# A change to a kernel

A Trainium2 kernel in raw Bass for eight cores. Each change is traced through the code before it is run; then its result is given, and at the end why.

## The inputs

The reference program's inputs, by name, type and shape, before any split over the cores:

~~~text
L0_attn_x: float32 [8, 2048, 1024]
L0_attn_W_kv: float32 [1024, 256]
L0_attn_g_kv: float32 [256]
L0_attn_W_kdec: float32 [256, 1024]
L0_attn_W_vdec: float32 [256, 1024]
L0_attn_W_q: float32 [1024, 512]
L0_attn_W_qdec: float32 [512, 1024]
L0_attn_W_krope: float32 [1024, 512]
L0_attn_W_qrope: float32 [512, 512]
L0_attn_W_o: float32 [1024, 1024]
L0_ffn_gate_w: float32 [8, 1024]
L0_ffn_beta: float32 [8]
L0_ffn_gate_proj_w: float32 [8, 1024, 2048]
L0_ffn_up_proj_w: float32 [8, 1024, 2048]
L0_ffn_down_proj_w: float32 [8, 2048, 1024]
L0_ffn_shared_gate_w: float32 [1, 1024, 2048]
L0_ffn_shared_up_w: float32 [1, 1024, 2048]
L0_ffn_shared_down_w: float32 [1, 2048, 1024]
L1_attn_time_mix_k: float32 [1024]
L1_attn_time_mix_v: float32 [1024]
L1_attn_time_mix_r: float32 [1024]
L1_attn_time_decay: float32 [1024]
L1_attn_time_first: float32 [1024]
L1_attn_Wk: float32 [1024, 1024]
L1_attn_Wv: float32 [1024, 1024]
L1_attn_Wr: float32 [1024, 1024]
L1_attn_Wo: float32 [1024, 1024]
L1_attn_ln_w: float32 [1024]
L1_attn_ln_b: float32 [1024]
L1_ffn_W1: float32 [1024, 4096]
L1_ffn_b1: float32 [4096]
L1_ffn_W2: float32 [4096, 1024]
L1_ffn_b2: float32 [1024]
~~~

## The kernel

This version passes the check below. Parts that the changes do not touch are left out, as marked.

~~~python
import numpy as np
import ml_dtypes
import concourse.bass as bass
import concourse.mybir as mybir
from concourse.bass_utils import run_bass_kernel_spmd
F32 = mybir.dt.float32
BF16 = mybir.dt.bfloat16
AF = mybir.ActivationFunctionType
ALU = mybir.AluOpType
AX = mybir.AxisListType.X
BF = ml_dtypes.bfloat16
T = 2048
NCORES = 8
QG = 512
NQG = T // QG
TC = 512
NTC = T // TC
NPOOL = 12
SHIFT = 10.0
NCH = 4
NPASS = 2
CPP = NCH // NPASS
ROWS = 8 * CPP * 128
NST = 2 * T // 128 + 7
NKEEP = 16
NWB = 4
I32 = mybir.dt.int32
U32 = mybir.dt.uint32
SCALE = float(1.0 / np.sqrt(96.0))
MIXK, MIXV, MIXR, DEC, FIRST, LNW, LNB = range(7)
def qs(qg):
    return slice(qg * QG, (qg + 1) * QG)
def ks(kt):
    return slice(kt * 128, (kt + 1) * 128)
def _fm(a):
    R = a.shape[0] // 128
    return np.ascontiguousarray(a.reshape(R, 128, a.shape[1]).transpose(1, 0, 2))
def _vec(a):
    R = a.shape[0] // 128
    return np.ascontiguousarray(a.reshape(R, 128).T)
# ... lines 41 to 109 left out
class Bump:
    def __init__(self, limit=229376, base=16544):
        self.pos = base
        self.peak = base
        self.limit = limit
    def alloc(self, nbytes):
        off = (self.pos + 31) & ~31
        self.pos = off + nbytes
        self.peak = max(self.peak, self.pos)
        assert self.pos <= self.limit, f"SBUF overflow: {self.pos} > {self.limit}"
        return off
    def mark(self):
        return self.pos
    def reset(self, mark):
        self.pos = mark
def sb(nc, lay, name, shape, dtype):
    n = 1
    for s in shape[1:]:
        n *= s
    nbytes = n * (2 if dtype == BF16 else 4)
    off = lay.alloc(nbytes)
    return nc.alloc_sbuf_tensor_at(name, list(shape), dtype, offset=off)
class NS:
    pass
def region(lay, at):
    r = Bump(lay.limit)
    r.pos = at
    return r
# ... lines 138 to 185 left out
    t.te = [sb(nc, lay, f"te{i}", [128, 8], F32) for i in range(4)]
# ... lines 187 to 209 left out
    t.x1 = [sb(nc, re, "x1a", [128, 4, 1024], F32)]
    t.atile = sb(nc, re, "atile", [128, 8, QG], BF16)
# ... lines 212 to 241 left out
    base = t.base = lay.mark()
# ... lines 243 to 326 left out
NEED = [n for n in dict.fromkeys(L0_INPUTS + L1_INPUTS) if n != "xtok"]
class Sems:
    def __init__(self, nc):
        self.nc = nc
        self.held = {}
    def __getitem__(self, name):
        if name not in self.held:
            self.held[name] = self.nc.alloc_semaphore(name=name)
        return self.held[name]
NCONST = 12
def sp_ln0(sp, t, s, aps, x_in, xtok):
    for name, dst in (("gate_wt", t.gate_wt), ("eye", t.eye), ("ones_sq", t.ones_sq),
                      ("tri", t.tri), ("ramps", t.ramps), ("beta", t.beta), ("gkv", t.gkv),
                      ("ones_row", t.ones_row), ("ones_bf", t.ones_bf),
                      ("ones256", t.ones256), ("mask2", t.mask2)):
        sp.dma_start(out=dst[:], in_=aps[name]).then_inc(s["const"], 16)
    for it in range(16):
        if it % 4 == 0:
            q = it // 4
            if q >= 2:
                sp.wait_ge(s["p_raw"], 4 * (q - 1))
            sp.dma_start(out=t.xf[q % 2][:], in_=x_in[:, :, qs(q)]).then_inc(s[f"xf{q % 2}"], 16)
        if it >= 4:
            sp.wait_ge(s["v_xn"], it - 3)
        sp.dma_start(out=t.xt[it % 4][:], in_=xtok[it]).then_inc(s[f"xt{it % 4}"], 16)
def zero_slots(sp, t, s, dram):
    sp.wait_ge(s["v_z"], 1)
    for j in range(0, NST, 3):
        sp.dma_start(out=dram["x_slots"][j * 128:(j + 3) * 128, :].rearrange(
            "(k p) f -> p k f", p=128), in_=t.zero[:]).then_inc(s["zero"], 16)
# ... lines 357 to 364 left out
    for it in range(17):
# ... lines 366 to 382 left out
    for it in range(17):
# ... lines 384 to 395 left out
def pe_ln0(te, t, s):
    te.wait_ge(s["const"], 16 * (NCONST - 1))
    te.wait_ge(s["v_k"], 2)
    for kc in range(8):
        last = te.matmul(t.pb[7][:, 0:8], t.ones_sq[:], t.gate_wt[:, kc, :],
                         start=(kc == 0), stop=(kc == 7))
    last.then_inc(s["p_ws"], 1)
    for it in range(16):
        q = it // 4
        te.wait_ge(s[f"xf{q % 2}"], 16 * (q // 2 + 1))
        for kc in range(8):
            last = te.matmul(t.pb[6][:, it * 8:it * 8 + 8], t.xf[q % 2][:, kc, ks(it % 4)],
                             t.gate_wt[:, kc, :], start=(kc == 0), stop=(kc == 7))
        last.then_inc(s["p_raw"], 1)
        te.wait_ge(s["v_xn"], it + 1)
        if it >= 2:
            te.wait_ge(s["s_xn"], it - 1)
        ps = t.pb[it % 2].bitcast(BF16)
        for kc in range(8):
            last = te.transpose(ps[:, ks(kc)], t.xn_tok[:, it, ks(kc)], t.eye_bf[:])
        last.then_inc(s["p_xt"], 1)
def over_tiles(row):
    return row.unsqueeze(1).broadcast_to([128, 16, 8])
def over_experts(col):
    return col.broadcast_to([128, 16, 8])
class Chain:
    def __init__(self, v, sem):
        self.v, self.sem, self.n = v, sem, 0
    def done(self, ins):
        ins.then_inc(self.sem, 1)
        self.n += 1
        self.v.wait_ge(self.sem, self.n)
N_MASK = 15
# ... lines 429 to 438 left out
    for it in range(16):
        last = v.max(out=t.m8[:, it, :], in_=t.lb[:, it, :])
    ch.done(last)
    for it in range(16):
# ... lines 443 to 454 left out
def act_route(a, t, s):
    a.wait_ge(s["v_rt"], 12)
    a.activation(t.prob[:], t.pl[:], AF.Sigmoid).then_inc(s["s_pr"], 1)
def pe_route(te, t, s):
    te.wait_ge(s["v_rt"], 12)
    m = t.msk[:].rearrange("p i e -> p (i e)")
    te.matmul(t.pb[6][:, 0:128], t.tri[:], m, start=True, stop=True)
    te.matmul(t.pb[7][:, 0:128], t.ones_sq[:], m, start=True, stop=True).then_inc(s["p_rt"], 1)
# ... lines 463 to 501 left out
def pool_scatter(g, t, s, dram):
    g.wait_ge(s["zero"], 16 * (NST // 3))
    g.wait_ge(s["v_xn"], 16)
    g.wait_ge(s["v_sl"], 1)
    for it in range(16):
        for k in range(2):
            g.indirect_dma_start(
                out=dram["x_slots"], out_offset=bass.IndirectOffsetOnAxis(
                    ap=t.slot[:, it, k:k + 1], axis=0),
                in_=t.xn_tok[:, it, :], in_offset=None).then_inc(s["scat"], 16)
N_CONV = 8 * NCH * 3
def convert(g, s, aps, dram, n):
    if n >= NCV:
        g.wait_ge(s[f"cv{n % NCV}"], 16 * (n // NCV))
    done = s[f"cv{n % NCV}"]
    p, m = n // (N_CONV // NPASS), n % (N_CONV // NPASS)
    rows = slice(m // 3 * 128, m // 3 * 128 + 128)
    if m % 3 < 2:
        cols = slice(m % 3 * 4096, m % 3 * 4096 + 4096)
        g.dma_start(out=dram[f"wgu{p}"][rows, cols], in_=aps["wgu"][p, rows, cols]).then_inc(done, 16)
    else:
        g.dma_start(out=dram[f"wdn{p}"][rows, :], in_=aps["wdn"][p, rows, :]).then_inc(done, 16)
def convert_half(g, s, aps, dram, k):
    n = N_WHOLE + k // 2
    if k >= 4:
        g.wait_ge(s[f"ch{k % 4}"], 16 * (k // 4))
    done = s[f"ch{k % 4}"]
    p, m = n // (N_CONV // NPASS), n % (N_CONV // NPASS)
    rows = slice(m // 3 * 128, m // 3 * 128 + 128)
    name, c0 = ("wgu", m % 3 * 4096) if m % 3 < 2 else ("wdn", 0)
    cols = slice(c0 + k % 2 * 2048, c0 + k % 2 * 2048 + 2048)
    g.dma_start(out=dram[f"{name}{p}"][rows, cols], in_=aps[name][p, rows, cols]).then_inc(done, 16)
def wait_converted(g, s, p):
    for i in range(NCV):
        g.wait_ge(s[f"cv{i}"], 16 * min(N_WHOLE, (p + 1) * N_CONV // NPASS) // NCV)
    if p == 1:
        for i in range(4):
            g.wait_ge(s[f"ch{i}"], 16 * (N_CONV - N_WHOLE) * 2 // 4)
NCV = 3
CV_SH, CV_LAT, CV_HEADS = 24, 8, 40
N_WHOLE = CV_SH + CV_LAT + CV_HEADS
def pe_shared(te, t, s):
    te.wait_ge(s["s_xn"], 16)
    for mc in range(16):
        te.wait_ge(s[f"sgu{mc % NWB}"], 32 * (mc // NWB + 1))
        for q in range(NQG):
            i = mc * NQG + q
            if i >= 2:
                te.wait_ge(s["s_sg"], i - 1)
            for kc in range(8):
                last = te.matmul(t.pb[q % 2][:], t.sg_sb[mc % NWB][:, kc, :],
                                 t.xn[:, kc, qs(q)], start=(kc == 0), stop=(kc == 7))
            last.then_inc(s["p_gu"], 1)
            if i >= 2:
                te.wait_ge(s["v_h"], i - 1)
            for kc in range(8):
                last = te.matmul(t.pb[2 + q % 2][:], t.su_sb[mc % NWB][:, kc, :],
                                 t.xn[:, kc, qs(q)], start=(kc == 0), stop=(kc == 7))
            last.then_inc(s["p_gu"], 1)
        if mc == 0:
            pe_route(te, t, s)
    te.wait_ge(s["sdw"], 16)
    te.wait_ge(s["v_h"], 64)
    for n in range(32):
        it, hf = n // 2, n % 2
        if n >= 2:
            te.wait_ge(s["v_ev"], n - 1)
        for mc in range(16):
            last = te.matmul(t.pb[4 + hf][:], t.hprime[:, mc, ks(it)],
                             t.sd_sb[:, mc, hf * 512:(hf + 1) * 512],
                             start=(mc == 0), stop=(mc == 15))
        last.then_inc(s["p_dn"], 1)
def act_shared(a, t, s):
    for i in range(16 * NQG):
        a.wait_ge(s["p_gu"], 2 * i + 1)
        if i >= 2:
            a.wait_ge(s["v_h"], i - 1)
        a.activation(t.sg[i % 2][:], t.pb[i % 2][:], AF.Silu).then_inc(s["s_sg"], 1)
# ... lines 580 to 593 left out
        it, hf = n // 2, n % 2
# ... lines 595 to 601 left out
def sp_shared(sp, t, s, aps, dram):
    sp.wait_ge(s["p_gu"], 128)
    sp.dma_start(out=t.cosT[:], in_=aps["cosT"]).then_inc(s["trig"], 16)
    sp.dma_start(out=t.sinT[:], in_=aps["sinT"]).then_inc(s["trig"], 16)
    for it in range(16):
        sp.wait_ge(s["v_ev"], 2 * it + 2)
        sp.dma_start(out=dram["shared"][it], in_=t.so[it % 2][:]).then_inc(s[f"so{it % 2}"], 16)
def load_shared(g, t, s, aps, mc):
    b = mc % NWB
    if mc >= NWB:
        g.wait_ge(s["p_gu"], 8 * (mc - NWB + 1))
    g.dma_start(out=t.sg_sb[b][:], in_=aps["sgw"][mc]).then_inc(s[f"sgu{b}"], 16)
    g.dma_start(out=t.su_sb[b][:], in_=aps["suw"][mc]).then_inc(s[f"sgu{b}"], 16)
def pool_shared(g, t, s, aps, dram):
    g.wait_ge(s["v_mv"], 10)
# ... lines 617 to 645 left out
def wait_stores(e, s):
    e.wait_ge(s["so0"], 16 * 8)
    e.wait_ge(s["so1"], 16 * 8)
def wait_shared(e, s):
    e.wait_ge(s["p_dn"], 32)
    e.wait_ge(s["v_ev"], 32)
    e.wait_ge(s["scat"], 16 * 32)
NE = 6
LAG = 2
U_DVE = {"q0": 0, "q1": 1, "q2": 2, "q3": 3, "r0": 4, "r1": 5, "kv0": 6, "kv1": 7,
         "r2": 8, "r3": 9, "r4": 10, "r5": 11, "r6": 12, "r7": 13}
U_PE = ["q0", "q1", "q2", "q3", "kv0", "kv1", "ms", "r0", "r1", "r2", "r3", "r4", "r5", "r6", "r7"]
def up_evicted(e, s, n):
    if n >= 60:
        i = n - 60
        e.wait_ge(s["d_v" if i % 2 == 0 else "a_v"], i // 2 + 1)
    elif U_PE[n % 15] == "ms":
        e.wait_ge(s["a_u"], 4 * (n // 15) + 3)
    else:
        e.wait_ge(s["d_u"], 14 * (n // 15) + U_DVE[U_PE[n % 15]] + 1)
# ... lines 666 to 694 left out
        kt, hf = i // 2, i % 2
# ... lines 696 to 701 left out
def v_dst(t, i):
    kt, hf = i // 2, i % 2
    cell = t.V[:, kt, 4 * hf:4 * hf + 4, :].rearrange("p a (k c) -> p a k c", k=3)
    return cell[:, :, 0:3:2, :]
def v_src(t, i):
    return t.pb[(60 + i) % 6].rearrange("p (a k c) -> p a k c", a=4, k=2)
# ... lines 708 to 725 left out
def dve_lat(v, t, s):
    wait_shared(v, s)
    v.wait_ge(s["trig"], 32)
    for q in range(NQG):
        for oc in range(4):
            v.wait_ge(s["p_u"], 15 * q + oc + 1)
            v.tensor_copy(t.q_c[:, oc, qs(q)], t.pb[(15 * q + oc) % 6]).then_inc(s["d_u"], 1)
        for j in range(8):
            n = 15 * q + 7 + j
# ... lines 735 to 744 left out
            dst, trig = (t.rp[i % 2], t.cosT) if j % 2 == 0 else (t.rr[i % 2], t.sinT)
            v.tensor_mul(dst[:], t.pb[n % 6], trig[:, qs(q)]).then_inc(s["d_u"], 1)
    for i in range(0, 32, 2):
        v.wait_ge(s["p_v"], i + 1)
        v.tensor_copy(v_dst(t, i), v_src(t, i)).then_inc(s["d_v"], 1)
def pool_lat(g, t, s, aps, dram):
# ... lines 751 to 753 left out
    for i in range(16):
# ... lines 755 to 759 left out
        g.wait_ge(s["d_u"], 14 * q + U_DVE[f"r{2 * quad + 1}"] + 1)
        g.tensor_add(t.rk[:, quad, qs(q)], t.rp[i % 2][:], t.rr[i % 2][:]).then_inc(s["g_rk"], 1)
        if i % 2 == 0:
            convert(g, s, aps, dram, CV_SH + i // 2)
def piece(g):
    h, r = g // 20, g % 20
    q = 0 if r < 2 else 1 if r < 6 else 2 if r < 12 else 3
    return h, q, r - q * (q + 1)
def tiles_of(q, i):
    if i < 2 * q:
        return [(2 * i, 0, 0), (2 * i + 1, 512, 0)]
    if i == 2 * q:
        return [(4 * q, 0, 0), (4 * q + 1, 512, 128)]
    return [(4 * q + 2, 0, 256), (4 * q + 3, 256, 384)]
def width(q, i):
    return 1024 if i < 2 * q else 896 if i == 2 * q else 384
def piece_end(a):
    q = a % 4
    return 20 * (a // 4) + (q + 1) * (q + 2)
def task_base(hp):
    return 24 * (hp // 2) + 16 * (hp % 2)
def n_tasks(hp):
    return 16 if hp % 2 == 0 else 8
def rope_task(hp, k):
    return (k // 2, k % 2) if hp % 2 == 0 and k < 8 else None
# ... lines 785 to 804 left out
def dve_task(v, t, s, hp, k):
# ... lines 806 to 809 left out
    if rope:
# ... lines 811 to 816 left out
        dst, trig = (t.rp[i % 2], t.cosT) if what == 0 else (t.rr[i % 2], t.sinT)
        v.tensor_mul(dst[:], ps, trig[:, qs(q)]).then_inc(s["d_t"], 1)
    else:
        c = k - (n_tasks(hp) - 8)
# ... lines 821 to 823 left out
        v.tensor_copy(dst[0:64, 0, qs(c % 4)], ps[0:64, :])
        v.tensor_copy(dst[0:64, 1, qs(c % 4)], ps[64:128, :]).then_inc(s["d_t"], 1)
def pool_task(g, t, s, hp, k):
    rope = rope_task(hp, k)
    if rope and rope[1] == 1:
        quad, q = hp // 2, rope[0]
        i = 4 * quad + q
        g.wait_ge(s["d_t"], task_base(hp) + k + 1)
        if quad >= 2:
            g.wait_ge(s["kq1"], 64 * (quad - 1))
        g.tensor_add(t.rq[:, quad % 2, qs(q)], t.rp[i % 2][:], t.rr[i % 2][:]).then_inc(s["g_rq"], 1)
def task_at(g):
    hp, r = g // 40 + 1, g % 40
    if hp < 8 and r % 2 == 1 and r // 2 < n_tasks(hp):
        return hp, r // 2
    return None
# ... lines 840 to 877 left out
def act_heads(a, t, s):
    for g in range(320):
        h, q, i = piece(g)
        w = width(q, i)
        a.wait_ge(s["p_sc"], g + 1)
        if g >= NE:
            a.wait_ge(s["p_av"], g - NE + 1)
        a.activation(t.expT[g % NE][:, 0:w], t.sc[g % 2][:, 0:w], AF.Exp, bias=t.neg10[:],
                     scale=SCALE).then_inc(s["s_ex"], 1)
# ... lines 887 to 907 left out
def pool_heads(g, t, s, aps, dram, top):
    for k in range(16):
        pool_task(g, t, s, 0, k)
    cv = CV_SH + CV_LAT
    for n in range(320):
        h, q, i = piece(n)
        if task_at(n):
            pool_task(g, t, s, *task_at(n))
        if i >= 2 * q:
            step = 512 if i == 2 * q else 256
            diag = t.expT[n % NE][:, 0:2 * step].rearrange("p (k c) -> p k c", k=2)[:, :, 0:128]
            g.wait_ge(s["s_ex"], n + 1)
            g.tensor_mul(diag, diag, t.mask2[:]).then_inc(s["g_mk"], 1)
        if (cv - CV_SH - CV_LAT) * 320 < CV_HEADS * (n + 1) - 1:
            convert(g, s, aps, dram, cv)
            cv += 1
        if n == 290:
            pool_first_weights(g, t, s, dram, top)
# ... lines 926 to 933 left out
        sp.dma_start(out=t.kT[hp % 2][64:96, hl, :], in_=t.rk[r:r + 32, hp // 2, :]).then_inc(sem, 16)
# ... lines 935 to 937 left out
        sp.dma_start(out=t.qT[hp % 2][64:96, hl, :],
                     in_=t.rq[r:r + 32, hp // 2 % 2, :]).then_inc(sem, 16)
def sp_heads(sp, t, s, dram):
    wait_stores(sp, s)
    sp_kq(sp, t, s, 0)
    for h in range(16):
        for q in range(NQG):
            a = 4 * h + q
            rows = slice(64 * (h % 2), 64 * (h % 2) + 64)
            sp.wait_ge(s["d_n"], a + 1)
            sp.dma_start(out=dram["aout"][rows, h // 2, qs(q)],
                         in_=t.ao[a % 4][rows, :]).then_inc(s[f"ao{a % 4}"], 16)
            if h % 2 == 0 and h < 14 and q == (0 if h // 2 % 2 == 0 else 2):
                sp_kq(sp, t, s, h // 2 + 1)
NT = NPASS * NST
N_STEP = NT * CPP
def wait_heads(e, s):
    for i in range(4):
        e.wait_ge(s[f"ao{i}"], 16 * 16)
def pe_turn(te, t, s, j):
    te.wait_ge(s[f"xs{j % 3}"], 16 * (j // 3 + 1))
    if j >= 1:
        te.wait_ge(s["d_xT"], j)
    ps = t.pb[4].bitcast(BF16)
    for kc in range(8):
        last = te.transpose(ps[:, ks(kc)], t.xs[j % 3][:, ks(kc)], t.eye_bf[:])
    last.then_inc(s["p_tx"], 1)
def pe_experts(te, t, s):
    wait_heads(te, s)
    pe_turn(te, t, s, 0)
    for n in range(N_STEP + 1):
# ... lines 969 to 987 left out
        if n < N_STEP:
# ... lines 989 to 991 left out
            last.then_inc(s["p_up2"], 1)
            if c == 0 and j + 1 < NT:
                pe_turn(te, t, s, j + 1)
        if n >= 1:
# ... lines 996 to 998 left out
            te.wait_ge(s[f"dn{c}"], 16 * (j + 1))
            if c == 0 and j >= 1:
                te.wait_ge(s["d_y"], 2 * j)
            for mt in range(4):
                for hf in range(2):
                    last = te.matmul(t.pb[6 + hf], t.hT[m % 2][:, mt, :],
                                     t.dn_sb[c][:, mt, hf * 512:(hf + 1) * 512],
                                     start=(c == 0 and mt == 0), stop=(c == CPP - 1 and mt == 3))
            last.then_inc(s["p_d"], 1)
def act_experts(a, t, s):
# ... lines 1009 to 1022 left out
def dve_turn(v, t, s, j):
    v.wait_ge(s["p_tx"], j + 1)
    if j >= 2:
        v.wait_ge(s["p_up2"], CPP * (j - 1))
    v.tensor_copy(t.xT[j % 2][:].rearrange("p c n -> p (c n)"),
                  t.pb[4].bitcast(BF16)).then_inc(s["d_xT"], 1)
def keeps(j):
    return j % NST < NKEEP
def y_no(j):
    return max(0, min(j, NST) - NKEEP) + max(0, j - NST)
def dve_y(v, t, s, j):
    v.wait_ge(s["p_d"], CPP * (j + 1))
    first = j < NST
    k = y_no(j)
    if not (first and keeps(j)):
        if k >= 2:
            v.wait_ge(s[f"yo{k % 2}"], 16 * (k // 2))
    if not first:
        if keeps(j):
            v.wait_ge(s["d_y"], 2 * (j - NST) + 2)
# ... lines 1043 to 1045 left out
    for hf in range(2):
# ... lines 1047 to 1053 left out
def dve_experts(v, t, s):
    wait_heads(v, s)
    dve_turn(v, t, s, 0)
    for n in range(N_STEP):
# ... lines 1058 to 1062 left out
        v.tensor_mul(t.h[n % 2][:], t.sge[n % 2][:], t.pb[2 + n % 2]).then_inc(s["d_h"], 1)
        if c == 0 and j + 1 < NT:
            dve_turn(v, t, s, j + 1)
        if c == 0 and j >= 1:
            dve_y(v, t, s, j - 1)
    dve_y(v, t, s, NT - 1)
def gather_gu(g, t, s, dram, j, c, top):
    if j >= 1:
        g.wait_ge(s["p_up2"], CPP * (j - 1) + c + 1)
    g.indirect_dma_start(
        out=t.gu_sb[c][:].rearrange("p a k m -> p (a k m)"), out_offset=None,
        in_=dram[f"wgu{j // NST}"],
        in_offset=bass.IndirectOffsetOnAxis(ap=t.widx[:, j % NST, c:c + 1], axis=0),
        bounds_check=top, oob_is_err=False).then_inc(s[f"gu{c}"], 16)
def gather_dn(g, t, s, dram, j, c, top):
    if j >= 1:
        g.wait_ge(s["p_d"], CPP * (j - 1) + c + 1)
    g.indirect_dma_start(
        out=t.dn_sb[c][:].rearrange("p m n -> p (m n)"), out_offset=None,
        in_=dram[f"wdn{j // NST}"],
        in_offset=bass.IndirectOffsetOnAxis(ap=t.widx[:, j % NST, c:c + 1], axis=0),
        bounds_check=top, oob_is_err=False).then_inc(s[f"dn{c}"], 16)
def pool_first_weights(g, t, s, dram, top):
    g.wait_ge(s["p_sc"], 280)
    g.wait_ge(s["p_t"], 96)
    g.wait_ge(s["d_t"], 96)
    g.wait_ge(s["g_rq"], 16)
    g.wait_ge(s["kq0"], 64 * 4)
    g.wait_ge(s["kq1"], 64 * 4)
    wait_converted(g, s, 0)
    for c in range(CPP):
        gather_gu(g, t, s, dram, 0, c, top)
    for c in range(CPP):
        gather_dn(g, t, s, dram, 0, c, top)
WLIST = (("wo", 8), ("w1", 32), ("wk", 8), ("wv", 8), ("wr", 8), ("wo1", 8), ("w2", 32))
N_WL = 104
WAT = {"wo": 0, "w1": 8, "wk": 40, "wv": 48, "wr": 56, "wo1": 64, "w2": 72}
def wsrc(aps, i):
    for name, n in WLIST:
        if i < n:
            return aps[name][i]
        i -= n
def pool_experts(g, t, s, aps, dram, top):
    wait_heads(g, s)
    n = 0
    i = 0
    for j in range(1, NT):
        if j == NST:
            wait_converted(g, s, 1)
        gather_gu(g, t, s, dram, j, 0, top)
        if j >= 2:
            gather_dn(g, t, s, dram, j - 1, 1, top)
        gather_gu(g, t, s, dram, j, 1, top)
        if n < 2 * (N_CONV - N_WHOLE):
            convert_half(g, s, aps, dram, n)
            n += 1
        elif j >= NST:
            for k in range(3):
                if i < N_WL:
                    if i >= 6:
                        g.wait_ge(s[f"wc{i % 6}"], 16 * (i // 6))
                    g.dma_start(out=dram["wl1"][i], in_=wsrc(aps, i)).then_inc(s[f"wc{i % 6}"], 16)
                    i += 1
        gather_dn(g, t, s, dram, j, 0, top)
        if n < 2 * (N_CONV - N_WHOLE):
            convert_half(g, s, aps, dram, n)
            n += 1
    gather_dn(g, t, s, dram, NT - 1, 1, top)
def sp_experts(sp, t, s, aps, xtok, dram):
    wait_heads(sp, s)
    sp.wait_ge(s["scat"], 16 * 32)
    for j in range(NT + 2):
        if j < NT:
            if j >= 3:
                sp.wait_ge(s["p_tx"], j - 2)
            sp.dma_start(out=t.xs[j % 3][:], in_=dram["x_slots"][ks(j % NST), :]).then_inc(s[f"xs{j % 3}"], 16)
            if j >= NST and not keeps(j):
                m = j - NST - NKEEP
                if m >= 2:
                    sp.wait_ge(s["d_y"], 2 * (j - 2) + 2)
                if m < 2:
                    sp.wait_ge(s["yo0"], 16 * ((y_no(NST) + 1) // 2))
                    sp.wait_ge(s["yo1"], 16 * (y_no(NST) // 2))
                sp.dma_start(out=t.yp[m % 2][:], in_=dram["y_part"][m]).then_inc(s[f"yp{m % 2}"], 16)
        i = j - 2
        if i >= 0 and not (i < NST and keeps(i)):
            k = y_no(i)
            dst = dram["y_part"][i - NKEEP] if i < NST else dram["y_slots"][ks(i - NST), :]
            sp.wait_ge(s["d_y"], 2 * (i + 1))
            sp.dma_start(out=dst, in_=t.y[k % 2][:]).then_inc(s[f"yo{k % 2}"], 16)
        if j == NT - 20:
            sp.dma_start(out=t.l1vecs[:], in_=aps["l1vecs"]).then_inc(s["l1c"], 16)
            sp.dma_start(out=t.b1[:], in_=aps["b1"]).then_inc(s["l1c"], 16)
            sp.dma_start(out=t.atile[:], in_=dram["aout"][:, :, qs(0)]).then_inc(s["l1c"], 16)
        if NT - 19 <= j < NT - 19 + N_EARLY:
            sp_weight(sp, t, s, dram, j - (NT - 19))
        if NT - 5 <= j < NT - 1:
            it = j - (NT - 5)
            sp.dma_start(out=t.x1[0][:, it, :], in_=xtok[it]).then_inc(s["l1c"], 16)
N_EARLY = 11
EARLY_LOADS = 16 * 7
H_FREE = 20
BANK_T = (0, 1, 4, 5, 2, 3, 6, 7)
def wait_experts(e, s):
    e.wait_ge(s["yo0"], 16 * ((y_no(NT) + 1) // 2))
    e.wait_ge(s["yo1"], 16 * (y_no(NT) // 2))
    e.wait_ge(s["p_d"], N_STEP)
def split(ci):
    return (16, 24) if ci == 0 else (8, 20)
def weight_stream():
    out = [("wo", 0, k) for k in range(16)]
    for ci in range(NTC):
        a, b = split(ci)
        out += [("w1", ci, k) for k in range(a)]
        out += [(kind, ci, k) for k in range(8) for kind in ("wk", "wv", "wr")]
        if ci + 1 < NTC:
            out += [("wo", ci + 1, k) for k in range(8)]
        out += [("w1", ci, k) for k in range(a, b)]
        if ci + 1 < NTC:
            out += [("wo", ci + 1, k) for k in range(8, 16)]
        out += [("w1", ci, k) for k in range(b, 32)]
        out += [("wo1", ci, k) for k in range(8)]
        out += [("w2", ci, k) for k in range(32)]
    return out
STREAM = weight_stream()
PLACE = {w: n for n, w in enumerate(STREAM)}
DONE = {"w1": ("p_w1", 32), "wk": ("p_k", 8), "wv": ("p_v1", 8), "wr": ("p_r", 8), "w2": ("p_w2", 32)}
def weight_used(e, s, n):
    kind, ci, k = STREAM[n]
    if kind == "wo":
        e.wait_ge(s["p_uo"], 8 * ci + 4 * (k // 8) + 4)
    elif kind == "wo1":
        e.wait_ge(s["p_y"], 8 * ci + 8)
    else:
        sem, per = DONE[kind]
        e.wait_ge(s[sem], per * ci + k + 1)
def sp_weight(sp, t, s, dram, n):
    kind, ci, k = STREAM[n]
    if n >= NPOOL:
        weight_used(sp, s, n - NPOOL)
    i = WAT[kind] + (k % 8 if kind == "wo" else k)
    sp.wait_ge(s[f"wc{i % 6}"], 16 * (i // 6 + 1))
    sp.dma_start(out=t.pool[n % NPOOL][:], in_=dram["wl1"][i]).then_inc(s[f"pw{n % NPOOL}"], 16)
def weight(te, t, s, kind, ci, k):
    n = PLACE[kind, ci, k]
    te.wait_ge(s[f"pw{n % NPOOL}"], 16 * (n // NPOOL + 1))
    return t.pool[n % NPOOL]
def half(hf):
    return slice(hf * 512, (hf + 1) * 512)
def pe_update(te, t, s, ci, pair):
    if pair == 0:
        te.wait_ge(*((s["l1c"], EARLY_LOADS) if ci == 0 else (s["at"], 16 * ci)))
    w = [weight(te, t, s, "wo", ci, 8 * pair + ic)[:].rearrange("p a b -> p (a b)") for ic in range(8)]
    for it in (2 * pair, 2 * pair + 1):
        if it >= 2:
            te.wait_ge(s["v_um"], 8 * ci + 2 * (it - 1))
        elif ci == 0:
            te.wait_ge(s["d_y"], 2 * NT)
            te.wait_ge(s["a_hT"], N_STEP)
        elif it == 0:
            te.wait_ge(s["a_h"], 32 * (ci - 1) + split(ci - 1)[0])
        else:
            te.wait_ge(s["v_sv"], 8 * ci)
        for hf in range(2):
            ps = t.pb[4 * (it % 2) + hf]
            for ic in range(8):
                last = te.matmul(ps, t.atile[:, ic, ks(it)], w[ic][:, half(hf)],
                                 start=(ic == 0), stop=(ic == 7))
            last.then_inc(s["p_uo"], 1)
def pe_turned(te, t, s, ci):
    for it in range(4):
# ... lines 1234 to 1243 left out
    for kc in range(8):
        if kc in (4, 5) and ci > 0:
            te.wait_ge(s["a_h"], 32 * ci)
        if kc >= 6:
            te.wait_ge(s["a_xe"], 4 * ci + kc - 3)
        for it in range(4):
            last = te.transpose(t.pb[BANK_T[kc]][:, ks(it)], t.xt_tok[:, it, ks(kc)], t.eye[:])
        last.then_inc(s["p_tf"], 1)
def pe_w1(te, t, s, ci, lo, hi):
    a = split(ci)[0]
    for oc in range(lo, hi):
        w = weight(te, t, s, "w1", ci, oc)
        if oc == 0:
            te.wait_ge(s["a_xe"], 4 * ci + 4)
# ... lines 1258 to 1261 left out
        elif oc == a:
            te.wait_ge(s["v_sk"], 8 * ci + 8)
        elif oc not in (1, a + 1):
            te.wait_ge(s["a_h"], 32 * ci + oc - 1)
        ps = t.pb[(0 if oc < a else 2) + oc % 2]
# ... lines 1267 to 1269 left out
def pe_kvr(te, t, s, ci):
    te.wait_ge(s["v_mx"], 8 * ci + 8)
    for oc in range(8):
        for kind, src, b, sem, free, old in (
                ("wk", t.mixk, 2, "p_k", "v_sk", 4), ("wv", t.mixv, 4, "p_v1", "v_sv", 6),
                ("wr", t.mixr, 6, "p_r", "a_sg", 8)):
            w = weight(te, t, s, kind, ci, oc)
            if oc >= 2:
                te.wait_ge(s[free], 8 * ci + oc - 1)
            elif oc == 0 and ci > 0:
                te.wait_ge(s["v_gb"], 8 * (ci - 1) + old)
            for kc in range(8):
# ... lines 1282 to 1284 left out
def pe_out(te, t, s, ci):
    w = [weight(te, t, s, "wo1", ci, kc)[:].rearrange("p a b -> p (a b)") for kc in range(8)]
    te.wait_ge(s["v_rk"], 8 * ci + 8)
    for n in range(8):
        it, hf = n // 2, n % 2
        if n >= 2:
            te.wait_ge(s["a_y"], 8 * ci + n - 1)
        elif ci + 1 < NTC:
            te.wait_ge(s["a_xk"], 8 * (ci + 1) + 3 + n)
        for kc in range(8):
            last = te.matmul(t.pb[4 + hf], t.rkv[:, kc, ks(it)], w[kc][:, half(hf)],
                             start=(kc == 0), stop=(kc == 7))
        last.then_inc(s["p_y"], 1)
    for hf in range(2):
        if hf == 0:
            te.wait_ge(s["a_h"], 32 * ci + 32)
            if ci + 1 < NTC:
                te.wait_ge(s["a_xk"], 8 * (ci + 1) + 6)
        else:
            te.wait_ge(s["a_y"], 8 * ci + 8)
            if ci + 1 < NTC:
                te.wait_ge(s["a_xk"], 8 * (ci + 1) + 8)
        for k in range(16):
            w2 = weight(te, t, s, "w2", ci, 16 * hf + k)[:].rearrange("p a b -> p (a b)")
            for i in range(2):
                ic = 2 * k + i
                for it in range(4):
                    last = te.matmul(t.pb[4 * hf + it], t.h1[:, ic, ks(it)], w2[:, half(i)],
                                     start=(ic == 0), stop=(ic == 31))
            last.then_inc(s["p_w2"], 1)
def pe_l1(te, t, s):
    pe_update(te, t, s, 0, 0)
    pe_update(te, t, s, 0, 1)
    pe_turned(te, t, s, 0)
    for ci in range(NTC):
        a, b = split(ci)
        more = ci + 1 < NTC
        pe_w1(te, t, s, ci, 0, a)
        pe_kvr(te, t, s, ci)
# ... lines 1324 to 1332 left out
def act_gate(a, t, s, ci, it):
    a.wait_ge(s["v_cb"], 2 * (4 * ci + it) + 2)
    a.activation(t.yb[it % 2][:], t.yb[it % 2][:], AF.Silu).then_inc(s["a_su"], 1)
def act_var(a, t, s, ci):
    p = ci % 2
    a.wait_ge(s["v_mv"], 16 + 4 * ci + 4)
    a.activation(t.ln1[p][:], t.mv1[p][:, :, 1], AF.Ln, bias=t.eps5[:],
                 scale=1.0).then_inc(s["a_ln"], 1)
    a.wait_ge(s["a_ln"], 4 * ci + 1)
    a.activation(t.rs1[p][:], t.ln1[p][:], AF.Exp, scale=-0.5).then_inc(s["a_ln"], 1)
def act_var2(a, t, s, ci):
    p = ci % 2
    a.wait_ge(s["v_ls"], 4 * ci + 3)
    a.activation(t.ln2[p][:], t.v2[p][:], AF.Ln, bias=t.eps5[:], scale=1.0).then_inc(s["a_ln"], 1)
    a.wait_ge(s["a_ln"], 4 * ci + 3)
    a.activation(t.rs2[p][:], t.ln2[p][:], AF.Exp, scale=-0.5).then_inc(s["a_ln"], 1)
def act_norm(a, t, s, ci, it):
    p = ci % 2
    a.wait_ge(s["v_ls"], 4 * ci + 2)
    if it == 0 and ci >= 2:
        a.wait_ge(s["v_o"], 8 * (ci - 1))
    a.activation(t.xn_bf[:, it, :], t.x1[p][:, it, :], AF.Identity, bias=t.nmr[p][:, it:it + 1],
                 scale=t.rs1[p][:, it:it + 1]).then_inc(s["a_xb"], 1)
def act_turned(a, t, s, ci):
    for it in range(4):
        a.wait_ge(s["p_tb"], 4 * ci + it + 1)
        a.copy(t.xnb[:, :, ks(it)],
               t.pb[6 + it % 2].bitcast(BF16).rearrange("p (c n) -> p c n", c=8)).then_inc(s["a_xe"], 1)
def act_xt(a, t, s, ci, kc):
    w, b = t.l1vecs[:, LNW, kc:kc + 1], t.l1vecs[:, LNB, kc:kc + 1]
    x, ps = t.xtk[kc % 4], t.pb[BANK_T[kc]]
    if ci > 0:
        a.wait_ge(s["a_xk"], 8 * (ci - 1) + kc + 1)
    if kc >= 4 or ci > 0:
        a.wait_ge(s["v_mx"], 8 * ci + kc - 3)
    a.copy(x[:, 0:1], t.carry_x[ci % 2][:, kc:kc + 1])
    a.wait_ge(s["p_tf"], 8 * ci + kc + 1)
    a.activation(x[:, 1:TC + 1], ps, AF.Identity, bias=b, scale=w)
    a.activation(t.carry_x[1 - ci % 2][:, kc:kc + 1], ps[:, TC - 1:TC], AF.Identity, bias=b,
                 scale=w).then_inc(s["a_xk"], 1)
def act_relu(a, t, s, ci, oc):
    b = (0 if oc < split(ci)[0] else 2) + oc % 2
    a.wait_ge(s["p_w1"], 32 * ci + oc + 1)
    a.activation(t.h1[:, oc, :], t.pb[b], AF.Relu, bias=t.b1[:, oc:oc + 1],
                 scale=1.0).then_inc(s["a_h"], 1)
def act_l1(a, t, s):
# ... lines 1379 to 1382 left out
    for it in range(4):
# ... lines 1384 to 1386 left out
    for it in range(4):
# ... lines 1388 to 1391 left out
    for ci in range(NTC):
# ... lines 1393 to 1419 left out
        if more:
            act_turned(a, t, s, ci + 1)
            for kc in range(4):
                act_xt(a, t, s, ci + 1, kc)
        a.wait_ge(s["v_o"], 8 * ci)
        for n in range(8):
            it, hf = n // 2, n % 2
# ... lines 1427 to 1435 left out
def dve_combine(v, t, s, ci, it):
    b, m = it % 2, 4 * ci + it
    n = 16 * (m // 2 + 1)
    v.wait_ge(s[f"ya{b}"], n)
    v.wait_ge(s[f"sh{b}"], n)
    v.scalar_tensor_tensor(t.sh[b][:], t.ya[b][:], t.prob[:, m, 0:1], t.sh[b][:],
                           ALU.mult, ALU.add).then_inc(s["v_cb"], 1)
    v.wait_ge(s["v_cb"], 2 * m + 1)
    v.wait_ge(s[f"yb{b}"], n)
    v.scalar_tensor_tensor(t.yb[b][:], t.yb[b][:], t.prob[:, m, 1:2], t.sh[b][:],
                           ALU.mult, ALU.add).then_inc(s["v_cb"], 1)
def dve_update(v, t, s, ci, it):
    b, p, m = it % 2, ci % 2, 4 * ci + it
    x = t.x1[p]
    v.wait_ge(s["a_su"], m + 1)
    for hf in range(2):
        v.wait_ge(s["p_uo"], 2 * m + hf + 1)
        v.tensor_mul(t.yb[b][:, half(hf)], t.yb[b][:, half(hf)],
                     t.pb[4 * (it % 2) + hf]).then_inc(s["v_um"], 1)
    v.wait_ge(s["v_um"], 2 * m + 2)
    if ci > 0:
        v.wait_ge(s["xu"], 64 * ci)
    v.tensor_add(x[:, it, :], x[:, it, :], t.yb[b][:]).then_inc(s["v_x1"], 1)
    v.wait_ge(s["v_x1"], m + 1)
    for hf in range(2):
        last = v.bn_stats(out=t.st1[b][:, hf, :], in_=x[:, it, half(hf)])
    last.then_inc(s["v_st"], 1)
    v.wait_ge(s["v_st"], 16 + m + 1)
    v.bn_aggr(out=t.mv1[p][:, it, :], in_=t.st1[b][:]).then_inc(s["v_mv"], 1)
def dve_norm(v, t, s, ci):
# ... lines 1466 to 1476 left out
    for it in range(4):
        v.tensor_scalar(t.xt_tok[:, it, :], t.x1[p][:, it, :], t.mv1[p][:, it, 0:1],
                        t.rr1[p][:, it:it + 1], ALU.subtract, ALU.mult).then_inc(s["v_xt"], 1)
def dve_mixes(v, t, s, ci):
# ... lines 1481 to 1495 left out
def dve_receive(v, t, s, ci, oc):
    v.wait_ge(s["a_sg"], 8 * ci + oc + 1)
    v.wait_ge(s["v_sv"], 8 * ci + oc + 1)
    v.tensor_mul(t.rkv[:, oc, :], t.sk[oc % 2][:], t.R[oc % 2][:]).then_inc(s["v_rk"], 1)
# ... lines 1500 to 1521 left out
def dve_gated(v, t, s, ci, n):
    v.wait_ge(s["a_g"], 8 * ci + n + 1)
    v.tensor_mul(t.g[n % 4][:], t.g[n % 4][:], t.s1[:, n % 4, half(n // 4)]).then_inc(s["v_gm"], 1)
def dve_result(v, t, s, ci, n):
    x = t.x1[ci % 2][:, n % 4, half(n // 4)]
    v.wait_ge(s["v_gm"], 8 * ci + n + 1)
    v.tensor_add(x, x, t.g[n % 4][:]).then_inc(s["v_o"], 1)
def dve_out(v, t, s, ci):
    p = ci % 2
    for it in range(4):
        v.wait_ge(s["a_y"], 8 * ci + 2 * it + 2)
        v.scalar_tensor_tensor(t.s1[:, it, :], t.x1[p][:, it, :], t.rs1[p][:, it:it + 1],
                               t.s1[:, it, :], ALU.mult, ALU.add).then_inc(s["v_s"], 1)
    v.wait_ge(s["v_s"], 4 * ci + 4)
    for hf in range(2):
        v.wait_ge(s["p_w2"], 32 * ci + 16 * (hf + 1))
        if ci > 0 or hf > 0:
            v.wait_ge(s["v_o"], 8 * ci + 4 * hf)
        for it in range(4):
            v.tensor_add(t.g[it][:], t.pb[4 * hf + it], t.b2[:, half(hf)]).then_inc(s["v_gb"], 1)
        for it in range(5):
            if it < 4:
# ... lines 1544 to 1546 left out
def dve_l1(v, t, s):
# ... lines 1548 to 1562 left out
    v.wait_ge(s["b2"], 16)
    for ci in range(NTC):
        if ci + 1 < NTC:
            dve_combine(v, t, s, ci + 1, 0)
            dve_combine(v, t, s, ci + 1, 1)
        dve_kvr(v, t, s, ci)
        if ci + 1 < NTC:
            dve_update(v, t, s, ci + 1, 0)
            dve_update(v, t, s, ci + 1, 1)
# ... lines 1572 to 1575 left out
            dve_norm(v, t, s, ci + 1)
            dve_mixes(v, t, s, ci + 1)
        dve_out(v, t, s, ci)
def load_sh(e, t, s, dram, m):
    if m >= 2:
        e.wait_ge(s["v_cb"], 2 * (m - 2) + 2)
    e.dma_start(out=t.sh[m % 2][:], in_=dram["shared"][m]).then_inc(s[f"sh{m % 2}"], 16)
def gather_y(g, t, s, dram, m, k):
    b = m % 2
    if m >= 2:
        g.wait_ge(*((s["v_cb"], 2 * (m - 2) + 1) if k == 0 else (s["v_x1"], m - 1)))
    dst, name = ((t.ya[b], f"ya{b}"), (t.yb[b], f"yb{b}"))[k]
    g.indirect_dma_start(
        out=dst[:], out_offset=None, in_=dram["y_slots"],
        in_offset=bass.IndirectOffsetOnAxis(ap=t.slot[:, m, k:k + 1], axis=0)).then_inc(s[name], 16)
def sp_l1(sp, t, s, aps, dram):
    wait_experts(sp, s)
    sp.dma_start(out=t.b2[:], in_=aps["b2"]).then_inc(s["b2"], 16)
    for n in range(N_EARLY, len(STREAM)):
        sp_weight(sp, t, s, dram, n)
def pool_l1(g, t, s, xtok, out, dram):
    wait_experts(g, s)
    for m in range(4):
        for k in range(2):
            gather_y(g, t, s, dram, m, k)
        load_sh(g, t, s, dram, m)
    for ci in range(NTC):
        if ci + 1 < NTC:
            g.wait_ge(s["p_uo"], 8 * (ci + 1))
            g.dma_start(out=t.atile[:], in_=dram["aout"][:, :, qs(ci + 1)]).then_inc(s["at"], 16)
            if ci >= 1:
                g.wait_ge(s["out"], 128 * ci)
            for it in range(4):
                m = 4 * (ci + 1) + it
                g.dma_start(out=t.x1[(ci + 1) % 2][:, it, :], in_=xtok[m]).then_inc(s["xu"], 16)
            for it in range(4):
                m = 4 * (ci + 1) + it
                for k in range(2):
                    gather_y(g, t, s, dram, m, k)
                load_sh(g, t, s, dram, m)
        for n in range(8):
            it, hf = n % 4, n // 4
            g.wait_ge(s["v_o"], 8 * ci + n + 1)
            g.dma_start(out=out[4 * ci + it][:, half(hf)],
                        in_=t.x1[ci % 2][:, it, half(hf)]).then_inc(s["out"], 16)
def tensor_program(te, t, s):
    pe_ln0(te, t, s)
    pe_shared(te, t, s)
    pe_lat(te, t, s)
    pe_heads(te, t, s)
    pe_experts(te, t, s)
    pe_l1(te, t, s)
def scalar_program(a, t, s):
    act_ln0(a, t, s)
    act_route(a, t, s)
    act_shared(a, t, s)
    act_lat(a, t, s)
    act_heads(a, t, s)
    act_experts(a, t, s)
    act_l1(a, t, s)
def vector_program(v, t, s):
    ch = Chain(v, s["v_rt"])
    dve_ln0(v, t, s)
    dve_route_a(v, t, s, ch)
    dve_shared(v, t, s, ch)
    dve_lat(v, t, s)
    dve_heads(v, t, s)
    dve_experts(v, t, s)
    dve_l1(v, t, s)
def gpsimd_program(g, t, s, aps, xtok, out, dram):
    pool_shared(g, t, s, aps, dram)
    pool_lat(g, t, s, aps, dram)
    top = g.to_reg(ROWS - 1)
    pool_heads(g, t, s, aps, dram, top)
    pool_experts(g, t, s, aps, dram, top)
    pool_l1(g, t, s, xtok, out, dram)
def sync_program(sp, t, s, aps, x_in, xtok, dram):
    sp_ln0(sp, t, s, aps, x_in, xtok)
    zero_slots(sp, t, s, dram)
    sp_shared(sp, t, s, aps, dram)
    sp_heads(sp, t, s, dram)
    sp_experts(sp, t, s, aps, xtok, dram)
    sp_l1(sp, t, s, aps, dram)
    sp.wait_ge(s["out"], 128 * NTC)
def build_program(packed, const):
    nc = bass.Bass("TRN2", target_bir_lowering=False)
    x_in = nc.dram_tensor("x", [128, 8, T], F32, kind="ExternalInput").ap()
    xtok = nc.dram_tensor("xtok", [16, 128, 1024], F32, kind="ExternalInput").ap()
    out = nc.dram_tensor("out", [16, 128, 1024], F32, kind="ExternalOutput").ap()
    aps = {}
    for nm in NEED:
        a = packed[nm] if nm in packed else const[nm]
        aps[nm] = nc.dram_tensor(nm, list(a.shape), BF16 if a.dtype == BF else F32,
                                 kind="ExternalInput").ap()
    dram = {
        "x_slots": nc.dram_tensor("x_slots", [NST * 128, 1024], BF16, kind="Internal").ap(),
        "y_slots": nc.dram_tensor("y_slots", [NST * 128, 1024], F32, kind="Internal").ap(),
        "shared": nc.dram_tensor("shared", [16, 128, 1024], F32, kind="Internal").ap(),
        "y_part": nc.dram_tensor("y_part", [NST - NKEEP, 128, 1024], F32, kind="Internal").ap(),
        "wgu0": nc.dram_tensor("wgu_bf0", [ROWS, 8192], BF16, kind="Internal").ap(),
        "wgu1": nc.dram_tensor("wgu_bf1", [ROWS, 8192], BF16, kind="Internal").ap(),
        "wdn0": nc.dram_tensor("wdn_bf0", [ROWS, 4096], BF16, kind="Internal").ap(),
        "wdn1": nc.dram_tensor("wdn_bf1", [ROWS, 4096], BF16, kind="Internal").ap(),
        "aout": nc.dram_tensor("aout", [128, 8, T], BF16, kind="Internal").ap(),
        "wl1": nc.dram_tensor("wl1", [N_WL, 128, 8, 128], BF16, kind="Internal").ap(),
    }
    lay = Bump()
    t = NS()
    alloc_all(nc, lay, t)
    ps = nc.alloc_psum_tensor("ps", [128, 8 * QG], F32)
    t.pb = [ps[:, i * QG:(i + 1) * QG] for i in range(8)]
    t.sc = [ps[:, 0:1024], ps[:, 1024:2048]]
    t.acc = [t.pb[4], t.pb[5]]
    s = Sems(nc)
    with nc.Block() as block:
        @block.sync
        def _(e):
            sync_program(e, t, s, aps, x_in, xtok, dram)
        @block.tensor
        def _(e):
            tensor_program(e, t, s)
        @block.vector
        def _(e):
            vector_program(e, t, s)
        @block.scalar
        def _(e):
            scalar_program(e, t, s)
        @block.gpsimd
        def _(e):
            gpsimd_program(e, t, s, aps, xtok, out, dram)
    return nc
def kernel(**inputs):
# ... lines 1708 to 1714 left out
    for b in range(NCORES):
        m = {"x": xs[b], "xtok": np.ascontiguousarray(x[b]).reshape(16, 128, 1024)}
        for nm in NEED:
            m[nm] = packed[nm] if nm in packed else const[nm]
# ... lines 1719 to 1725 left out
~~~

## The check

Each version is built for the chip and then run in the instruction-level simulator with its race detector on. The run must end, and the outputs must be finite and agree with the reference within bounds. A version can fail by a data race, a semaphore race, a deadlock, NaN or inf, wrong values, a read of memory that it has not written, or a refusal by the build. The simulator fills memory that was never written with NaN and refuses most reads of bytes that still belong to an earlier tile.

## Change 1, to the kernel above

~~~diff
--- before.py
+++ after.py
@@ -1094,14 +1094,6 @@
         gather_gu(g, t, s, dram, 0, c, top)
     for c in range(CPP):
         gather_dn(g, t, s, dram, 0, c, top)
-WLIST = (("wo", 8), ("w1", 32), ("wk", 8), ("wv", 8), ("wr", 8), ("wo1", 8), ("w2", 32))
-N_WL = 104
-WAT = {"wo": 0, "w1": 8, "wk": 40, "wv": 48, "wr": 56, "wo1": 64, "w2": 72}
-def wsrc(aps, i):
-    for name, n in WLIST:
-        if i < n:
-            return aps[name][i]
-        i -= n
 def pool_experts(g, t, s, aps, dram, top):
     wait_heads(g, s)
     n = 0
@@ -1117,12 +1109,14 @@
             convert_half(g, s, aps, dram, n)
             n += 1
         elif j >= NST:
-            for k in range(3):
-                if i < N_WL:
-                    if i >= 6:
-                        g.wait_ge(s[f"wc{i % 6}"], 16 * (i // 6))
-                    g.dma_start(out=dram["wl1"][i], in_=wsrc(aps, i)).then_inc(s[f"wc{i % 6}"], 16)
-                    i += 1
+            if i < len(TABLED):
+                if i >= 2:
+                    g.wait_ge(s[f"wc{i % 2}"], 16 * (i // 2))
+                kind, k = TABLED[i]
+                g.dma_start(out=dram["wl1"][WAT[kind] + k], in_=aps[kind][k]).then_inc(s[f"wc{i % 2}"], 16)
+                i += 1
+            if NT - 19 <= j < NT - 19 + N_EARLY:
+                cast_weight(g, t, s, aps, j - (NT - 19))
         gather_dn(g, t, s, dram, j, 0, top)
         if n < 2 * (N_CONV - N_WHOLE):
             convert_half(g, s, aps, dram, n)
@@ -1154,8 +1148,6 @@
             sp.dma_start(out=t.l1vecs[:], in_=aps["l1vecs"]).then_inc(s["l1c"], 16)
             sp.dma_start(out=t.b1[:], in_=aps["b1"]).then_inc(s["l1c"], 16)
             sp.dma_start(out=t.atile[:], in_=dram["aout"][:, :, qs(0)]).then_inc(s["l1c"], 16)
-        if NT - 19 <= j < NT - 19 + N_EARLY:
-            sp_weight(sp, t, s, dram, j - (NT - 19))
         if NT - 5 <= j < NT - 1:
             it = j - (NT - 5)
             sp.dma_start(out=t.x1[0][:, it, :], in_=xtok[it]).then_inc(s["l1c"], 16)
@@ -1170,7 +1162,7 @@
 def split(ci):
     return (16, 24) if ci == 0 else (8, 20)
 def weight_stream():
-    out = [("wo", 0, k) for k in range(16)]
+    out = [("wo", 0, k) for k in range(8)]
     for ci in range(NTC):
         a, b = split(ci)
         out += [("w1", ci, k) for k in range(a)]
@@ -1187,32 +1179,74 @@
 STREAM = weight_stream()
 PLACE = {w: n for n, w in enumerate(STREAM)}
 DONE = {"w1": ("p_w1", 32), "wk": ("p_k", 8), "wv": ("p_v1", 8), "wr": ("p_r", 8), "w2": ("p_w2", 32)}
+N_WL = 104
+WAT = {"wo": 0, "w1": 8, "wk": 40, "wv": 48, "wr": 56, "wo1": 64, "w2": 72}
+TABLED = [("wo1", k) for k in range(8)] + [("w2", k) for k in range(32)]
+def row(n):
+    kind, ci, k = STREAM[n]
+    return WAT[kind] + (k % 8 if kind == "wo" else k)
+CAST = {}
+for _n, (_kind, _ci, _k) in enumerate(STREAM):
+    if _kind not in ("wo1", "w2") and row(_n) not in CAST:
+        CAST[row(_n)] = _n
+CAST_NO = {n: c for c, n in enumerate(CAST.values())}
+CAST_SEM = [(f"ch{i}", 192) for i in range(4)] + [(f"sgu{i}", 128) for i in range(4)]
 def weight_used(e, s, n):
     kind, ci, k = STREAM[n]
     if kind == "wo":
-        e.wait_ge(s["p_uo"], 8 * ci + 4 * (k // 8) + 4)
+        e.wait_ge(s["p_uo"], 8 if ci == 0 else 8 * ci + 4 * (k // 8) + 4)
     elif kind == "wo1":
         e.wait_ge(s["p_y"], 8 * ci + 8)
     else:
         sem, per = DONE[kind]
         e.wait_ge(s[sem], per * ci + k + 1)
+def cast_done(e, s, c):
+    name, base = CAST_SEM[c % 8]
+    e.wait_ge(s[name], base + 16 * (c // 8 + 1))
+def row_stored(e, s, c):
+    e.wait_ge(s[f"ws{c % 4}"], 16 * (c // 4 + 1))
+def place_free(e, s, n):
+    if n >= NPOOL:
+        weight_used(e, s, n - NPOOL)
+        if n - NPOOL in CAST_NO:
+            row_stored(e, s, CAST_NO[n - NPOOL])
+def cast_weight(g, t, s, aps, n):
+    kind, ci, k = STREAM[n]
+    c = CAST_NO[n]
+    place_free(g, s, n)
+    if c >= 8:
+        cast_done(g, s, c - 8)
+    g.dma_start(out=t.pool[n % NPOOL][:], in_=aps[kind][k]).then_inc(s[CAST_SEM[c % 8][0]], 16)
 def sp_weight(sp, t, s, dram, n):
+    if n in CAST_NO:
+        c = CAST_NO[n]
+        cast_done(sp, s, c)
+        if c >= 4:
+            row_stored(sp, s, c - 4)
+        sp.dma_start(out=dram["wl1"][row(n)], in_=t.pool[n % NPOOL][:]).then_inc(s[f"ws{c % 4}"], 16)
+        return
+    place_free(sp, s, n)
     kind, ci, k = STREAM[n]
-    if n >= NPOOL:
-        weight_used(sp, s, n - NPOOL)
-    i = WAT[kind] + (k % 8 if kind == "wo" else k)
-    sp.wait_ge(s[f"wc{i % 6}"], 16 * (i // 6 + 1))
-    sp.dma_start(out=t.pool[n % NPOOL][:], in_=dram["wl1"][i]).then_inc(s[f"pw{n % NPOOL}"], 16)
+    if (kind, k) in TABLED:
+        i = TABLED.index((kind, k))
+        sp.wait_ge(s[f"wc{i % 2}"], 16 * (i // 2 + 1))
+    else:
+        row_stored(sp, s, CAST_NO[CAST[row(n)]])
+    sp.dma_start(out=t.pool[n % NPOOL][:], in_=dram["wl1"][row(n)]).then_inc(s[f"pw{n % NPOOL}"], 16)
 def weight(te, t, s, kind, ci, k):
     n = PLACE[kind, ci, k]
-    te.wait_ge(s[f"pw{n % NPOOL}"], 16 * (n // NPOOL + 1))
+    if n in CAST_NO:
+        cast_done(te, s, CAST_NO[n])
+    else:
+        before = [m for m in range(n % NPOOL, n + 1, NPOOL) if m not in CAST_NO]
+        te.wait_ge(s[f"pw{n % NPOOL}"], 16 * len(before))
     return t.pool[n % NPOOL]
 def half(hf):
     return slice(hf * 512, (hf + 1) * 512)
 def pe_update(te, t, s, ci, pair):
     if pair == 0:
         te.wait_ge(*((s["l1c"], EARLY_LOADS) if ci == 0 else (s["at"], 16 * ci)))
-    w = [weight(te, t, s, "wo", ci, 8 * pair + ic)[:].rearrange("p a b -> p (a b)") for ic in range(8)]
+    w = [weight(te, t, s, "wo", ci, (8 * pair if ci else 0) + ic)[:].rearrange("p a b -> p (a b)") for ic in range(8)]
     for it in (2 * pair, 2 * pair + 1):
         if it >= 2:
             te.wait_ge(s["v_um"], 8 * ci + 2 * (it - 1))
@@ -1591,33 +1625,45 @@
 def sp_l1(sp, t, s, aps, dram):
     wait_experts(sp, s)
     sp.dma_start(out=t.b2[:], in_=aps["b2"]).then_inc(s["b2"], 16)
-    for n in range(N_EARLY, len(STREAM)):
+    for n in range(len(STREAM)):
         sp_weight(sp, t, s, dram, n)
-def pool_l1(g, t, s, xtok, out, dram):
-    wait_experts(g, s)
-    for m in range(4):
+def load_tokens(g, t, s, xtok, dram, ci):
+    g.wait_ge(s["p_uo"], 8 * ci)
+    g.dma_start(out=t.atile[:], in_=dram["aout"][:, :, qs(ci)]).then_inc(s["at"], 16)
+    if ci >= 2:
+        g.wait_ge(s["out"], 128 * (ci - 1))
+    for it in range(4):
+        g.dma_start(out=t.x1[ci % 2][:, it, :], in_=xtok[4 * ci + it]).then_inc(s["xu"], 16)
+def load_outputs(g, t, s, dram, ci, pair):
+    for m in (4 * ci + 2 * pair, 4 * ci + 2 * pair + 1):
         for k in range(2):
             gather_y(g, t, s, dram, m, k)
         load_sh(g, t, s, dram, m)
+def store_out(g, t, s, out, ci):
+    for n in range(8):
+        it, hf = n % 4, n // 4
+        g.wait_ge(s["v_o"], 8 * ci + n + 1)
+        g.dma_start(out=out[4 * ci + it][:, half(hf)],
+                    in_=t.x1[ci % 2][:, it, half(hf)]).then_inc(s["out"], 16)
+def pool_l1(g, t, s, aps, xtok, out, dram):
+    wait_experts(g, s)
+    load_outputs(g, t, s, dram, 0, 0)
+    load_outputs(g, t, s, dram, 0, 1)
+    for n in sorted(CAST_NO):
+        if n >= N_EARLY:
+            cast_weight(g, t, s, aps, n)
+        if STREAM[n] == ("w1", 0, 12):
+            load_outputs(g, t, s, dram, 1, 0)
+        if STREAM[n] == ("wk", 0, 2):
+            load_tokens(g, t, s, xtok, dram, 1)
+    load_outputs(g, t, s, dram, 1, 1)
     for ci in range(NTC):
-        if ci + 1 < NTC:
-            g.wait_ge(s["p_uo"], 8 * (ci + 1))
-            g.dma_start(out=t.atile[:], in_=dram["aout"][:, :, qs(ci + 1)]).then_inc(s["at"], 16)
-            if ci >= 1:
-                g.wait_ge(s["out"], 128 * ci)
-            for it in range(4):
-                m = 4 * (ci + 1) + it
-                g.dma_start(out=t.x1[(ci + 1) % 2][:, it, :], in_=xtok[m]).then_inc(s["xu"], 16)
-            for it in range(4):
-                m = 4 * (ci + 1) + it
-                for k in range(2):
-                    gather_y(g, t, s, dram, m, k)
-                load_sh(g, t, s, dram, m)
-        for n in range(8):
-            it, hf = n % 4, n // 4
-            g.wait_ge(s["v_o"], 8 * ci + n + 1)
-            g.dma_start(out=out[4 * ci + it][:, half(hf)],
-                        in_=t.x1[ci % 2][:, it, half(hf)]).then_inc(s["out"], 16)
+        if ci + 2 < NTC:
+            load_outputs(g, t, s, dram, ci + 2, 0)
+        store_out(g, t, s, out, ci)
+        if ci + 2 < NTC:
+            load_tokens(g, t, s, xtok, dram, ci + 2)
+            load_outputs(g, t, s, dram, ci + 2, 1)
 def tensor_program(te, t, s):
     pe_ln0(te, t, s)
     pe_shared(te, t, s)
@@ -1648,7 +1694,7 @@
     top = g.to_reg(ROWS - 1)
     pool_heads(g, t, s, aps, dram, top)
     pool_experts(g, t, s, aps, dram, top)
-    pool_l1(g, t, s, xtok, out, dram)
+    pool_l1(g, t, s, aps, xtok, out, dram)
 def sync_program(sp, t, s, aps, x_in, xtok, dram):
     sp_ln0(sp, t, s, aps, x_in, xtok)
     zero_slots(sp, t, s, dram)
@@ -1676,8 +1722,8 @@
         "wgu1": nc.dram_tensor("wgu_bf1", [ROWS, 8192], BF16, kind="Internal").ap(),
         "wdn0": nc.dram_tensor("wdn_bf0", [ROWS, 4096], BF16, kind="Internal").ap(),
         "wdn1": nc.dram_tensor("wdn_bf1", [ROWS, 4096], BF16, kind="Internal").ap(),
+        "wl1": nc.dram_tensor("wl1", [N_WL, 128, 8, 128], BF16, kind="Internal").ap(),
         "aout": nc.dram_tensor("aout", [128, 8, T], BF16, kind="Internal").ap(),
-        "wl1": nc.dram_tensor("wl1", [N_WL, 128, 8, 128], BF16, kind="Internal").ap(),
     }
     lay = Bump()
     t = NS()
~~~

### Trace

1. Hunks in order.
 - `WLIST`, `wsrc` go; `N_WL`, `WAT` move lower.
 - `pool_experts`: three `wl1` copies per trip become one copy from `TABLED` on `wc0`/`wc1`, plus `cast_weight` into `t.pool` for early places.
 - `sp_experts`: the early `sp_weight` calls go.
 - `weight_stream`: chunk 0 loads `wo` 8 times, not 16.
 - New tables `TABLED`, `CAST`, `CAST_NO`, `CAST_SEM` (`ch0..3` from 192, `sgu0..3` from 128); new `cast_done`, `row_stored` (`ws0..3`), `place_free`, `cast_weight`; `sp_weight` and `weight` are rewritten.
 - `pe_update` reuses the first eight `wo` tiles for pair 1 of chunk 0.
 - `sp_l1` runs the stream from 0; `pool_l1` is split into `load_tokens`, `load_outputs`, `store_out`, with casts between.
 - `pool_l1` takes `aps`; the `wl1` declaration moves below `wdn1`.

2. Semaphore bases. Is 192 the resting value of `ch{i}`? `N_CONV` = 8·4·3 = 96, `N_WHOLE` = 24+8+40 = 72, so there are 48 halves, 12 per semaphore, 12·16 = 192. `wait_converted(g, s, 1)` at `j == NST` waits for exactly 16·24·2/4 = 192 before any cast. For `sgu{i}`: 16 `mc` over 4 buffers, 4 visits of 32, total 128; PE waits 128 in `pe_shared` before the `p_gu` that much later work follows. The bases hold. `cast_done(g, s, c - 8)` precedes the next increment of the same name, so a wait is met by one increment only.

3. Cast table. Stream: n=0..7 `wo`, 8..23 `w1` 0..15, 24..47 `wk`/`wv`/`wr`, 48..55 `wo` of chunk 1, 56..63 `w1` 16..23, 64..71 `wo` again, 72..79 `w1` 24..31, 80..87 `wo1`, 88..119 `w2`. Rows of `wo` for chunk 1 are already in `CAST`, so 48..55 are ordinary loads. `CAST_NO` has 8+32+24 = 64 entries in rising n. Early casts n = 0..10 (`N_EARLY` = 11) all lie in it, with j = NT−19..NT−9, and n < 12 needs no freed place. The casting DMA is issued on gpsimd, where the Trainium skill places DMAs that change dtype. What `t.pool` overlays in the expert phase is in left-out allocation lines, so nothing is concluded about it.

4. Place reuse. Cast n=12 runs `place_free`: `weight_used(0)` gives `p_uo >= 8`, and `row_stored(0)` gives `ws0 >= 16`. The store of n=0 is issued by SP in `sp_l1` after `cast_done(sp, s, 0)`. So neither PE's read nor the store's read is still open when the new cast lands. `p_uo >= 8` is both pairs of chunk 0, matching the reuse in `pe_update`. For n=48 SP waits `row_stored` of the row's own cast before reading `wl1`. PE's `weight` counts only non-cast visits on `pw{n % 12}`, which is what SP increments. Closed by these waits.

5. Pool order in `pool_l1`. Does a gather block the casts? At n=20 `load_outputs(1, 0)` waits `v_cb >= 5` (m=4) and `v_x1 >= 3`, up to `v_cb >= 8` and `v_x1 >= 4`; these come from chunk 0 updates, which need only `wo` 0..7, cast early. At n=30 `load_tokens(1)` waits `p_uo >= 8`. `load_outputs(1, 1)` follows all casts and waits `v_x1 >= 5`, which needs chunk 1's `wo` loads from SP and `xu >= 64`, already issued. No cycle appears here in the printed lines.

6. The tabled copies. `TABLED` has 8 `wo1` plus 32 `w2` = 40 entries. The issuing code is `elif j >= NST:` with `if i < len(TABLED):` and one `i += 1` per trip. `NST` = 4096/128 + 7 = 39 and `NT` = 78. The first branch, `if n < 48`, is spent after j=24, since n grows by 2 per trip. The trips that reach the new code are j = 39..77 of `range(1, NT)`: 78 − 39 = 39 trips. First trip j=39 copies i=0; j=58 copies i=19; last trip j=77 copies i=38, `("w2", 30)`. Does anything copy i=39, `("w2", 31)`? After the loop stands only `gather_dn(g, t, s, dram, NT - 1, 1, top)`, and `pool_l1` casts only `CAST_NO`, which excludes `w2`. The removed code made three per trip, 117 slots for 104 rows, so the shortfall is new.

7. Consequence. SP reaches n=119, `("w2", 0, 31)`: `i` = 39, wait `wc1 >= 16 * (39 // 2 + 1)` = 320. Increments of `wc1` come from odd i = 1, 3, ..., 37: 19 of them, 304. The wait is never met. It precedes the read of `wl1` row 103, so that unwritten row is not read. Could left-out lines raise `wc1`? The left-out Pool parts belong to `pool_shared` and `pool_lat`, long before, and the previous code's counts on `wc1` started from zero; no printed line adds to it.

8. Spread of the stall. PE in `pe_out`, ci=0, hf=1, k=15 calls `weight(..., "w2", 0, 31)` and waits on its `pw` name, which SP alone raises. Then `p_w2` stops at 31, DVE's `p_w2 >= 32` in `dve_out` is never met for hf=1, `v_o` stays short, and Pool's `store_out(0)` stops at its fifth store. SP's closing `out` wait never arrives.

9. Other places. `x1` reload in `load_tokens(2)` waits `out >= 128`, ordering it behind the stores of chunk 0. `atile` waits `p_uo` of the chunk before. The `ya`/`yb`/`sh` buffers keep their `v_cb` and `v_x1` waits. No earlier race was found.

10. Weighing. The missing fortieth copy is certain on every schedule, because it is a count of Python trips, and the wait in front of the read turns it into a hang instead of NaN. Nothing printed fails sooner. Forecast: SP waits for ever on `wc1`, and the run stops in a deadlock.

Verdict before the run: it deadlocks (chance of passing: 3 in 100).

### Result

The version deadlocked.

~~~text
DeadlockException: Deadlock detected!
simulate(): machine quiescent with 5 timeline(s) still parked — deadlock:
  Core 0: SP is stuck at I-1277 (EventSemaphore, just before kernel.py:1235): wc1 (Sem170) is 304 and must be >= 320. Everything found on this core that adds to it has run; PL I-26257 (DMACopy, kernel.py:1116) is the last in program order.
  Core 0: PE is stuck at I-14804 (EventSemaphore, just before kernel.py:1346): pw11 (Sem168) is 64 and must be >= 80. SP I-1278 (DMACopy, kernel.py:1235) would add 16, but comes 1 instruction after I-1277, where SP is stuck; 26 more instructions would add to it.
  Core 0: PL is stuck at I-26565 (EventSemaphore, just before kernel.py:1646): v_o (Sem251) is 4 and must be >= 5. DVE I-21000 (TensorTensor, kernel.py:1562) would add 1, but comes 11 instructions after I-20989, where DVE is stuck; 27 more instructions would add to it.
  Core 0: DVE is stuck at I-20989 (EventSemaphore, just before kernel.py:1575): p_w2 (Sem172) is 31 and must be >= 32. PE I-14812 (Matmult, kernel.py:1346) would add 1, but comes 8 instructions after I-14804, where PE is stuck; 96 more instructions would add to it.
  Core 0: ACT is stuck at I-24317 (EventSemaphore, just before kernel.py:1469): v_gb (Sem224) is 4 and must be >= 5. DVE I-20991 (TensorTensor, kernel.py:1575) would add 1, but comes 2 instructions after I-20989, where DVE is stuck; 27 more instructions would add to it.
~~~

## Trying a fix

Step 6 already found this fault: 39 trips for the 40 entries of `TABLED`. SP's line in the message is step 7's wait, `wc1` at 304 against 320; PE's `pw11` at 64, DVE's `p_w2` at 31 and Pool's `v_o` at 4 are the spread in step 8.

~~~diff
--- before.py
+++ after.py
@@ -1109,5 +1109,5 @@
             convert_half(g, s, aps, dram, n)
             n += 1
-        elif j >= NST:
+        elif j >= NST - 1:
             if i < len(TABLED):
                 if i >= 2:
~~~

Trips j = 38 to 77 are 40, so i = 39 is copied at j = 77 and `wc1` ends at 320. At j = 38 the halves are long spent, row 80 of `wl1` has no earlier user, and the casts keep their own bound at j = 59. The count is certain. The remaining risk is a fault in chunks 1 to 3, which the first run never finished; their printed waits close without a cycle. Chance of passing: 90 in 100.

The patched version passed the check.

The patched version passed, so 40 trips drain the table and chunks 1 to 3 now finish in simulation; it was not run on a chip. The patch cures the fault and gives up nothing of the change: each copy starts one trip earlier, and only the first comes before `wait_converted(g, s, 1)`, on which it does not depend. The forecast's "row 80 of `wl1`" is false: `WAT["wo1"]` is 64, so i = 0 writes row 64; 80 is its place in `STREAM`.

## Why change 1 failed

The rule is arithmetic in the code: the trips that reach the copy, times the copies per trip, must cover the table, unless code after the loop copies the rest; here none does. Before the change, three copies per trip gave 117 slots for 104 rows. A chip would be harmed too: the instruction stream holds a wait that no instruction satisfies, and the Trainium skill's page on debugging hangs lists an unsatisfiable semaphore wait as a cause.

The trace in hindsight. The forecast was right, and step 6 decided it. Steps 7 and 8 predicted SP's wait, PE's, DVE's and Pool's stop at its fifth store, as the message shows; ACT's stop on `v_gb`, which DVE's stop causes, they did not name. Step 8 left the `pw` name open; place 119 % 12 = 11 gives `pw11`. Step 3 left the overlay of `t.pool` open because allocation lines are not printed; the patched version's pass leaves no fault reported there in simulation.

To carry over. When a copy loop's rate per trip, its range or its table changes, count the trips that reach the branch against the length of the table it must drain, and compare the final semaphore total with the largest wait on it.
